# A change to a kernel

A Trainium2 kernel in raw Bass. Each change is traced through the code before it is run; then its result is given, and at the end why.

## The inputs

The reference program's inputs, by name, type and shape:

~~~text
x: float32 [3125, 128]
src: int32 [50000]
dst: int32 [50000]
L0_gnn_gate_w: float32 [256, 1]
L0_gnn_gate_b: float32 [1]
L1_gnn_Wl: float32 [2, 128, 512]
L1_gnn_bl: float32 [2, 512]
L1_gnn_Wr: float32 [2, 128, 512]
L1_gnn_br: float32 [2, 512]
L1_gnn_att: float32 [2, 4, 128]
L1_gnn_bias: float32 [2, 128]
L1_gnn_ln_g: float32 [2, 128]
L1_gnn_ln_b: float32 [2, 128]
L3_gnn_W_self1: float32 [128, 128]
L3_gnn_W_neigh1: float32 [128, 128]
L3_gnn_b1: float32 [128]
L3_gnn_W_self2: float32 [128, 128]
L3_gnn_W_neigh2: float32 [128, 128]
L3_gnn_b2: float32 [128]
~~~

## The kernel

This version passes the check below. Parts that the changes do not touch are left out, as marked.

~~~python
from contextlib import ExitStack, contextmanager
import concourse.bass as bass
from concourse import mybir
F32 = mybir.dt.float32
BF16 = mybir.dt.bfloat16
U16 = mybir.dt.uint16
I32 = mybir.dt.int32
ALU = mybir.AluOpType
ACT = mybir.ActivationFunctionType
P = 128
N = 3125
E = 50000
C = 128
H = 4
LAYERS = 2
NODE_TILES = -(-N // P)
NODES_FULL = N // P
NODES_REST = N - NODES_FULL * P
EDGE_TILES = -(-E // P)
EDGES_FULL = E // P
EDGES_REST = E - EDGES_FULL * P
EDGE_BLOCKS = -(-EDGE_TILES // P)
SLOT_BLOCKS = 4
GROUP = 8
WIDE = 16
HALF = GROUP // 2
SLOTS = -(-(EDGE_TILES + NODE_TILES - 1) // (2 * WIDE)) * 2 * WIDE
SB = SLOTS // SLOT_BLOCKS
ITERS = SLOTS // GROUP
# ... lines 30 to 35 stand in the diff
ACC_BANKS = -(-(SIDE + NODE_TILES * (H + 1)) // BANK)
W_SHIFT = 3
W_NODES = 1 << W_SHIFT
WINDOWS = -(-N // W_NODES)
W_COLS = NODE_TILES * W_NODES
SPARE = 4
WSLOTS = -(-(EDGE_TILES + WINDOWS) // 16) * 16
NEG = -1e30
LN_EPS = 1e-5
SLOPE = 0.2
L0_EPS = 0.1
assert SLOTS % SLOT_BLOCKS == 0 and SB <= P and ACC_BANKS < BANKS and SLOTS >= EDGE_TILES + NODE_TILES - 1
assert SIDE % BANK + NODE_TILES * (H + 1) <= BANK
def rows_of(ap, offset, n):
    return bass.AP(ap.tensor, ap.offset + offset, [[0, P], [1, n]])
def fresh(nc, name):
    return f"{name}_{nc.next_id()}"
def linker(engine, sem):
    count = [0]
    def link(ins):
        count[0] += 1
        ins.then_inc(sem, 1)
        engine.wait_ge(sem, count[0])
    return link
@contextmanager
def phase(nc, **counts):
    s, every = {}, []
    for name, n in counts.items():
        handles = [nc.alloc_semaphore(name=fresh(nc, name)) for _ in range(n or 1)]
        every += handles
        s[name] = handles if n else handles[0]
    with nc.Block() as block:
        yield block, s
    nc.clear_and_free_semaphores(every)
    nc.all_engine_barrier()
def make_slots(nc, c, src, dst, rel_rows, dst_line):
    with ExitStack() as ctx:
        def sb(name, shape, dt=F32):
            return ctx.enter_context(nc.sbuf_tensor(fresh(nc, name), shape, dt))
# ... lines 75 to 84 left out
        first = sb("first", [P, EDGE_BLOCKS])
# ... lines 86 to 102 left out
        ps = ctx.enter_context(nc.psum_tensor(fresh(nc, "slot_ps"), [P, BANKS * BANK], F32))
        PRE, SRC, DST, TIL, USE, REL, ROW, BRK = (k * BANK for k in range(BANKS))
        with phase(nc, pads=0, loads=0, iotas=0, vec=0, pe=0, row_parts=0, rows_out=0, rows_back=0) as (block, s):
            @block.gpsimd
            def _(pool):
                link = linker(pool, s["iotas"])
                link(nc.gpsimd.iota(slot_no[:, :], [[1, SLOTS]], base=0, channel_multiplier=0,
                                    allow_small_or_imprecise_dtypes=True))
                link(nc.gpsimd.iota(tile_id[:, :], [[P, EDGE_BLOCKS]], base=0, channel_multiplier=1,
                                    allow_small_or_imprecise_dtypes=True))
                link(nc.gpsimd.memset(outside[:, :], -5.0))
# ... lines 114 to 236 left out
def norm_relu(nc, c, x, out, gain=None, shift=None, dot=None):
    ACT_TILES = 10
    with ExitStack() as ctx:
# ... lines 240 to 244 left out
        if dot is not None:
            prod = ctx.enter_context(nc.sbuf_tensor(fresh(nc, "prod"), [P, C], F32))
        with phase(nc, stats=0, var=0, std=0, scaled=0, shifted=0, rows=0, vec=0) as (block, s):
            @block.vector
            def _(dve):
# ... lines 250 to 276 left out
                nc.vector.tensor_scalar(mine, mine, 0.0, None, ALU.max).then_inc(s["rows"], 1)
                if dot is not None:
                    dve.wait_ge(s["rows"], 1 + ACT_TILES)
                    for k in range(2):
                        for t in range(NODE_TILES):
                            link(nc.vector.scalar_tensor_tensor(
                                out=prod[:, :], in0=out[:, t, :], scalar=1.0, in1=dot[0][:, k * C:(k + 1) * C],
                                op0=ALU.mult, op1=ALU.mult,
                                accum_out=dot[2][:, t:t + 1] if k else dot[1][:, t, C:C + 1]))
            @block.scalar
            def _(act):
                act.wait_ge(s["vec"], 1)
                nc.scalar.activation(std[:, :], std[:, :], ACT.Sqrt).then_inc(s["std"], 1)
                if gain is not None:
                    for t in range(0, NODE_TILES, 5):
                        act.wait_ge(s["shifted"], t + 5)
                        nc.scalar.activation(out[:, t:t + 5, :], out[:, t:t + 5, :], ACT.Relu)
                    return
                act.wait_ge(s["vec"], 3)
                for t in range(ACT_TILES):
                    nc.scalar.activation(out[:, t, :], x[:, t, :], ACT.Relu, bias=bias[:, t:t + 1],
                                         scale=rstd[:, t:t + 1]).then_inc(s["rows"], 1)
def first_indices(nc, c, idx_ready, group):
    n = group // 2
    for half in range(2):
        nc.vector.tensor_copy(c.idx_now[:, half * n:(half + 1) * n],
                              c.idx[:, half * n:(half + 1) * n]).then_inc(idx_ready[half], 1)
def gather_rows(nc, c, pool, rows, table, s, filled=None):
    group = rows.shape[1]
    n = group // 2
    with pool.Fori(0, SLOTS // group) as i:
        for u in range(group):
            half = u // n
# ... lines 310 to 314 left out
            if filled is not None or u % n == 0:
                pool.sem_inc(s["let_go"], 1)
            nc.gpsimd.indirect_dma_start(
                out=rows[:, u, :], out_offset=None, in_=table,
                in_offset=bass.IndirectOffsetOnAxis(ap=c.idx_now[:, u:u + 1], axis=0),
                compute_op=ALU.bypass if filled is None else ALU.add).then_inc(s["gathered"][u], 16)
def next_indices(nc, c, copy, i, half, idx_ready, group):
    n = group // 2
    copy(c.idx_now[:, half * n:(half + 1) * n],
         c.idx[:, bass.ds((i + 1) * group + half * n, n)]).then_inc(idx_ready[half], 1)
# ... lines 325 to 330 left out
        last = nc.tensor.matmul(acc[:, b * BANK:(b + 1) * BANK], c.zeros[:, 0:P], c.zeros[:, :], start=True, stop=True)
    return last
def spread_rows(sp, rel_rows, spread, s, group):
    n = group // 2
    def load(first_slot, half):
        sp.dma_start(spread[:, half, :], bass.AP(rel_rows.tensor, (first_slot + half * n) * P,
                                                 [[0, P], [1, n * P]])).then_inc(s["spread"][half], 16)
    for half in range(2):
        load(0, half)
    with sp.Fori(0, SLOTS // group) as i:
        for half in range(2):
            sp.wait_ge(s["hot_t"], 2 * i + 1 + half)
            load((i + 1) * group, half)
    for half in range(2):
        sp.wait_ge(s["spread"][half], 16 * (SLOTS // group + 1))
def gat_weights(nc, c, g, layer, Wl, Wr, bl, br, att, bias, ln_g, ln_b):
    with nc.sbuf_tensor(fresh(nc, "prod_w"), [P, C], F32) as prod, nc.sbuf_tensor(fresh(nc, "bl_all"), [P, HC], F32) as bl_all:
        with phase(nc, loads=0, vec=0) as (block, s):
            @block.sync
            def _(sp):
                sp.dma_start(g.w[0][:, 0:HC], Wl[layer, :, :]).then_inc(s["loads"], 16)
                sp.dma_start(g.w[1][:, 0:HC], Wr[layer, :, :]).then_inc(s["loads"], 16)
                sp.dma_start(g.att[:, :], rows_of(att, layer * HC, HC)).then_inc(s["loads"], 16)
                sp.dma_start(bl_all[:, :], rows_of(bl, layer * HC, HC)).then_inc(s["loads"], 16)
                sp.dma_start(g.b_sum[:, 0:HC], rows_of(br, layer * HC, HC)).then_inc(s["loads"], 16)
                sp.dma_start(g.b_out[:, :], rows_of(bias, layer * C, C)).then_inc(s["loads"], 16)
                sp.dma_start(g.gain[:, :], rows_of(ln_g, layer * C, C)).then_inc(s["loads"], 16)
                sp.dma_start(g.shift[:, :], rows_of(ln_b, layer * C, C)).then_inc(s["loads"], 16)
            @block.vector
            def _(dve):
                link = linker(dve, s["vec"])
                dve.wait_ge(s["loads"], 8 * 16)
                link(nc.vector.tensor_tensor(out=g.b_sum[:, 0:HC], in0=g.b_sum[:, 0:HC], in1=bl_all[:, :], op=ALU.add))
                for m in (g.w[0], g.w[1], g.b_sum):
                    for h in range(H):
                        link(nc.vector.scalar_tensor_tensor(
                            out=prod[:, :], in0=m[:, h * C:(h + 1) * C], scalar=SLOPE, in1=g.att[:, h * C:(h + 1) * C],
                            op0=ALU.mult, op1=ALU.mult, accum_out=m[:, HC + h:HC + h + 1]))
                for h in range(H):
                    link(nc.vector.scalar_tensor_tensor(out=g.b_out[:, :], in0=bl_all[:, h * C:(h + 1) * C],
                                                        scalar=1.0 / H, in1=g.b_out[:, :], op0=ALU.mult, op1=ALU.add))
def gat_tables(nc, c, g, h, xl_table):
    U = 5
# ... lines 374 to 382 stand in the diff
                    nc.tensor.transpose(ps[:, TURNED, t % 2, 0:P], h[:, t, :], c.ident[:, :]).then_inc(s["turned"], 1)
                turn(0)
                for t in range(NODE_TILES):
                    if t + 1 < NODE_TILES:
                        turn(t + 1)
                    pe.wait_ge(s["h_t"], t + 1)
                    if t >= 2:
                        pe.wait_ge(s["xl"], t - 1)
                        pe.wait_ge(s["xr"], t - 1)
                    nc.tensor.matmul(ps[:, LEFT, t % 2, :], h_t[:, t % 2, :], g.w[0][:, 0:HC], start=True, stop=True)
                    nc.tensor.matmul(ps[:, RIGHT, t % 2, :], h_t[:, t % 2, :], g.w[1][:, 0:HC], start=True, stop=True)
                    for k in range(2):
                        last = nc.tensor.matmul(ps[:, LINEAR, t % 2, k * H:(k + 1) * H], h_t[:, t % 2, :],
                                                g.w[k][:, HC:XLW], start=True, stop=True)
                    last.then_inc(s["proj"], 1)
            @block.scalar
            def _(act):
                def take_turned(t):
                    act.wait_ge(s["turned"], t + 1)
# ... lines 402 to 454 stand in the diff
                                              in1=g.att[:, h * C:(h + 1) * C], op0=ALU.max, op1=ALU.mult,
                                              accum_out=part[:, h:h + 1])
    return last
# ... lines 458 to 472 stand in the diff
            @block.tensor
            def _(pe):
                with pe.Fori(0, ITERS) as i:
                    tiles = load_tiles(nc, c, i, GROUP)
# ... lines 477 to 535 stand in the diff
        return ap.rearrange("r (b h e) -> r b h e", b=SLOT_BLOCKS, h=H)
    def over_heads(brk):
        return brk.unsqueeze(2).to_broadcast([SB, SLOT_BLOCKS, H, P])
    er, es, run, more, brk_f, brk_b = (part(k) for k in range(6))
    with ExitStack() as ctx:
        carry = ctx.enter_context(nc.sbuf_tensor(fresh(nc, "carry"), [SB, SLOT_BLOCKS * H], F32))
        ends = ctx.enter_context(nc.sbuf_tensor(fresh(nc, "ends"), [SB, SLOT_BLOCKS * H], F32))
        over = ctx.enter_context(nc.sbuf_tensor(fresh(nc, "over"), [H, SLOTS + 2], F32))
        slot_keep = ctx.enter_context(nc.sbuf_tensor(fresh(nc, "slot_keep"), [H, SLOTS], F32))
        ps = ctx.enter_context(nc.psum_tensor(fresh(nc, "soft_ps"), [P, BANKS * BANK], F32))
        with phase(nc, masked=0, turned=0, rows=0, ends=0, slots=0, over=0, carried=0, pick=0, ex=0, vec=0, breaks=0,
                   alpha=0, back=0) as (block, s):
            @block.tensor
            def _(pe):
                for n, e in enumerate((c.e, c.e_self)):
# ... lines 551 to 556 left out
                    last.then_inc(s["turned"], 1)
                pe.wait_ge(s["rows"], 2)
# ... lines 559 to 578 left out
            def _(act):
                nc.scalar.copy(split(brk_f), over_heads(c.brk_before[:, :, :])).then_inc(s["breaks"], 1)
                nc.scalar.copy(split(brk_b), over_heads(c.brk_after[:, :, :])).then_inc(s["breaks"], 1)
                for n, to in enumerate((er, es)):
                    act.wait_ge(s["turned"], n + 1)
                    nc.scalar.copy(to, ps[0:SB, n * ROWS:(n + 1) * ROWS]).then_inc(s["rows"], 1)
# ... lines 585 to 591 left out
            def _(dve):
# ... lines 593 to 626 left out
                dve.wait_ge(s["rows"], 2)
# ... lines 628 to 630 left out
                nc.vector.tensor_tensor(out=er, in0=er, in1=run, op=ALU.subtract).then_inc(s["pick"], 1)
                nc.vector.tensor_tensor(out=es, in0=es, in1=run, op=ALU.subtract).then_inc(s["pick"], 1)
# ... lines 633 to 635 left out
                scan(2, er, brk_f, None, False, total=True)
                scan(3, run, brk_b, c.open_to_end[:, :, :], True)
                link(nc.vector.tensor_tensor(out=run, in0=run, in1=es, op=ALU.add))
                link(nc.vector.reciprocal(run, run))
                nc.vector.tensor_tensor(out=es, in0=er, in1=run, op=ALU.mult)\
                  .then_inc(s["alpha"], 1)
def gat_messages(nc, c, g, xl_table, h, inv_deg):
    HOTS = 4
    with ExitStack() as ctx:
        hot = ctx.enter_context(nc.sbuf_tensor(fresh(nc, "hot_a"), [P, HOTS, H, P], F32))
        plain = ctx.enter_context(nc.sbuf_tensor(fresh(nc, "plain"), [P, 2, HALF, P], F32))
# ... lines 647 to 653 stand in the diff
            @block.scalar
            def _(act):
                with act.Fori(0, ITERS) as i:
                    for half in range(2):
                        for u in range(half * HALF, (half + 1) * HALF):
                            act.wait_ge(s["gathered"][u], 16 * i + 16)
                        next_indices(nc, c, nc.scalar.copy, i, half, s["idx_ready"], GROUP)
            @block.vector
            def _(dve):
                first_indices(nc, c, s["idx_ready"], GROUP)
                dve.sem_inc(s["used"], GROUP)
                dve.sem_inc(s["hot"], GROUP)
                nc.vector.memset(c.e[:, :, H:H + 1], 1.0)
                with dve.Fori(0, ITERS) as i:
                    for u in range(GROUP):
                        half, r = u // HALF, u % HALF
                        if r == 0:
                            dve.wait_ge(s["used"], GROUP * i + u + HALF)
                            dve.wait_ge(s["hot"], GROUP * i + u + HALF)
                            nc.vector.tensor_tensor(
                                out=plain[:, half, :, :], in0=c.iota[:, :].unsqueeze(1).to_broadcast([P, HALF, P]),
                                in1=c.rel[:, bass.ds(i * GROUP + u, HALF)].unsqueeze(2).to_broadcast([P, HALF, P]),
                                op=ALU.is_equal).then_inc(s["plain"], 1)
                            dve.wait_ge(s["plain"], 2 * i + half + 1)
                        dve.wait_ge(s["used"], GROUP * i + u + 1 + GROUP - HOTS)
                        nc.vector.tensor_tensor(
# ... lines 680 to 682 left out
                            .to_broadcast([P, H, P]), op=ALU.mult).then_inc(s["hot"], 1)
            @block.tensor
            def _(pe):
                clear_sums(nc, c, acc).then_inc(s["cleared"], 1)
                pe.wait_ge(s["cleared"], 1)
                with pe.Fori(0, ITERS) as i:
                    tiles = load_tiles(nc, c, i, GROUP)
                    for u in range(GROUP):
                        pe.wait_ge(s["hot"], GROUP * i + u + 1 + GROUP)
                        pe.wait_ge(s["gathered"][u], 16 * i + 16)
                        for k in range(H):
                            nc.tensor.matmul(acc[:, bass.ds(tiles[u] * C, C)], hot[:, u % HOTS, k, :],
                                             c.rows[:, u, k * C:(k + 1) * C], start=False, stop=False,
                                             skip_group_check=True)
                        nc.tensor.matmul(acc[:, bass.ds(tiles[u] * (H + 1) + SIDE, H + 1)], plain[:, u // HALF, u % HALF, :],
                                         c.e[:, bass.ds(i * GROUP + u, 1), :].rearrange("p a h -> p (a h)"),
                                         start=False, stop=False, skip_group_check=True).then_inc(s["used"], 1)
        with phase(nc, vec=0, mixed=0) as (block, s):
            @block.vector
            def _(dve):
                link = linker(dve, s["vec"])
                side = acc[:, SIDE:SIDE + NODE_TILES * (H + 1)].rearrange("p (t k) -> p t k", k=H + 1)
# ... lines 705 to 722 left out
def window_slots(nc, c, src, dst, lo, key, bank, place):
    HALF_W = WSLOTS // 2
    with ExitStack() as ctx:
        def sb(name, shape, dt=F32):
            return ctx.enter_context(nc.sbuf_tensor(fresh(nc, name), shape, dt))
# ... lines 728 to 740 left out
        first = sb("w_first", [P, EDGE_BLOCKS])
# ... lines 742 to 752 left out
        ps = ctx.enter_context(nc.psum_tensor(fresh(nc, "win_ps"), [P, 4, 2, BANK], F32))
        LO, HI, DST, WIN = range(4)
        with phase(nc, pads=0, loads=0, iotas=0, vec=0, pe=0) as (block, s):
            @block.gpsimd
            def _(pool):
                link = linker(pool, s["iotas"])
                link(nc.gpsimd.iota(slot_no[:, :], [[1, WSLOTS]], base=0, channel_multiplier=0,
                                    allow_small_or_imprecise_dtypes=True))
                link(nc.gpsimd.iota(tile_id[:, :], [[P, EDGE_BLOCKS]], base=0, channel_multiplier=1,
                                    allow_small_or_imprecise_dtypes=True))
# ... lines 763 to 849 left out
            def _(act):
                act.wait_ge(s["pe"], 2)
                nc.scalar.copy(lo[:, :].rearrange("p (k s) -> p k s", k=2), ps[:, LO, :, 0:HALF_W])
# ... lines 853 to 868 left out
def count_edges(nc, c, lo, key, bank, place, counts):
    G = 16
    HOTS = 8
    QUAD = 4
    LEAD = BANKS - 2
    with ExitStack() as ctx:
# ... lines 875 to 877 left out
        ps = ctx.enter_context(nc.psum_tensor(fresh(nc, "count_ps"), [P, BANKS * BANK], F32))
# ... lines 879 to 882 left out
        with phase(nc, numbers=0, cleared=0, hot=0, added=0, taken=0) as (block, s):
            @block.gpsimd
            def _(pool):
                nc.gpsimd.iota(numbers[:, :], [[1, W_COLS]], base=0, channel_multiplier=0,
                               allow_small_or_imprecise_dtypes=True).then_inc(s["numbers"], 1)
# ... lines 888 to 890 left out
                dve.sem_inc(s["added"], HOTS)
# ... lines 892 to 901 left out
            def _(pe):
# ... lines 903 to 907 left out
                with pe.Fori(0, WSLOTS // G) as i:
                    now = load(bank, 0, i, mybir.EngineType.PE, (BANKS - 1) * BANK)
# ... lines 910 to 921 left out
            def _(act):
                act.sem_inc(s["taken"], LEAD)
                flat = counts[:, :, :].rearrange("p w c -> p (w c)")
                with act.Fori(0, WSLOTS // G) as i:
                    before = load(bank, BANKS - 1, i, mybir.EngineType.Activation, (BANKS - 1) * BANK)
                    to = load(place, 0, i, mybir.EngineType.Activation, (WINDOWS + SPARE) * W_COLS)
# ... lines 928 to 936 left out
def gate_row(nc, c, h_wide, node_gate, gate_b, gate_src, v_line):
    with nc.sbuf_tensor(fresh(nc, "v_rows"), [NODE_TILES, P], F32) as v_rows, \
            nc.psum_tensor(fresh(nc, "v_ps"), [NODE_TILES, P], F32) as ps:
        with phase(nc, turned=0, copied=0, stored=0) as (block, s):
            @block.tensor
            def _(pe):
                nc.tensor.transpose(ps[:, :], node_gate[:, :], c.ident[:, :]).then_inc(s["turned"], 1)
            @block.vector
            def _(dve):
                nc.vector.tensor_scalar(gate_src[:, :], h_wide[:, :, C], gate_b, None, ALU.add)
                dve.wait_ge(s["turned"], 1)
                nc.vector.tensor_copy(v_rows[:, :], ps[:, :]).then_inc(s["copied"], 1)
            @block.sync
            def _(sp):
                sp.wait_ge(s["copied"], 1)
                sp.dma_start(v_line.rearrange("(t p) -> t p", p=P), v_rows[:, :]).then_inc(s["stored"], 16)
                sp.wait_ge(s["stored"], 16)
def gated_layer(nc, c, counts, counts_line, work, inv, gate_src, v_line, x, h):
# ... lines 955 to 958 left out
    with ExitStack() as ctx:
        wgt = ctx.enter_context(nc.sbuf_tensor(fresh(nc, "wgt"), [P, BUFS, BANK], F32))
        total_v = ctx.enter_context(nc.sbuf_tensor(fresh(nc, "total_v"), [P, BANK], F32))
        v_all, total, sum_t = (work[:, k, :, :] for k in range(3))
        ps = ctx.enter_context(nc.psum_tensor(fresh(nc, "gated_ps"), [P, 3, 2, BANK], F32))
# ... lines 964 to 978 left out
        with phase(nc, v=2, saved=0, tanh=0, exp=0, wgt=0, used=0, added=0, added_v=0, sum_t=0, prod=0, res=0, vec=0)\
                as (block, s):
            @block.sync
            def _(sp):
                for q, (low, size) in enumerate(chunks):
                    if q >= 2:
                        sp.wait_ge(s["tanh"], step(q - 1, 0))
                    sp.dma_start(v_all[:, q % 2, 0:size * W_NODES], rows_of(v_line, low * W_NODES, size * W_NODES))\
                      .then_inc(s["v"][q % 2], 16)
                    sp.dma_start(counts_line[:, low:low + size, :], counts[:, 1 + low:1 + low + size, :])\
                      .then_inc(s["saved"], 16)
                sp.wait_ge(s["saved"], 16 * len(chunks))
# ... lines 991 to 1020 left out
                        nc.gpsimd.tensor_copy(to, wgt[:, n % BUFS, 0:width(n)]).then_inc(s["added"], 1)
# ... lines 1022 to 1052 left out
            def _(dve):
# ... lines 1054 to 1062 left out
                def result(q):
                    tiles = tiles_of(q)
                    own = inv[:, tiles[0]:tiles[-1] + 1]
# ... lines 1066 to 1075 left out
                for q, (low, size) in enumerate(chunks):
                    for k in range(NODE_TILES):
# ... lines 1078 to 1083 left out
                        if by_vector(n):
                            to = total_v[:, 0:width(n)]
# ... lines 1086 to 1101 left out
def dense_layer(nc, c, counts, work, h, inv_deg, x, sage=None, table=None, counts_line=None):
# ... lines 1103 to 1105 left out
    with ExitStack() as ctx:
        cnt = ctx.enter_context(nc.sbuf_tensor(fresh(nc, "cnt"), [P, BUFS, BANK], F32))
        sum_t, h_t, res = (work[:, k, :, :] for k in range(3))
        ps = ctx.enter_context(nc.psum_tensor(fresh(nc, "dense_ps"), [P, 4, 2, BANK], F32))
# ... lines 1110 to 1114 left out
        with phase(nc, cast_a=0, cast_d=0, used=0, summed=0, sum_t=0, turned=0, h_t=0, prod=0, vec=0, res=0,
                   stored=2, restored=len(chunks)) as (block, s):
# ... lines 1117 to 1187 left out
            def _(dve):
                link = linker(dve, s["vec"])
                def result(q):
                    tiles = tiles_of(q)
# ... lines 1192 to 1212 left out
                    else:
                        to = x[:, tiles[0]:tiles[-1] + 1, :]
# ... lines 1215 to 1223 left out
            def _(sp):
# ... lines 1225 to 1228 left out
                if table is not None:
                    for q in range(len(chunks)):
                        tiles = tiles_of(q)
# ... lines 1232 to 1237 left out
def graph_layers(nc, x_in, src, dst, gate_w, gate_b, Wl, bl, Wr, br, att, bias, ln_g, ln_b,
# ... lines 1239 to 1246 left out
    with ExitStack() as ctx, ExitStack() as early:
        def sb(name, shape, dt=F32, within=ctx):
            return within.enter_context(nc.sbuf_tensor(fresh(nc, name), shape, dt))
# ... lines 1250 to 1255 left out
        class c:
            iota = sb("iota", [P, P])
            part = sb("part", [P, 1])
            ident = sb("ident", [P, P])
            ones = sb("ones", [P, P])
            zeros = sb("zeros", [P, BANK], BF16)
        with phase(nc, clear=0, loads=0) as (block, s):
            @block.vector
            def _(dve):
                nc.vector.memset(x[:, :, :], 0.0).then_inc(s["clear"], 1)
            @block.sync
            def _(sp):
                sp.wait_ge(s["clear"], 1)
                sp.dma_start(x[:, 0:NODES_FULL, :], x_in[0:NODES_FULL * P, :].rearrange("(t p) c -> p t c", p=P))\
                  .then_inc(s["loads"], 16)
                sp.dma_start(x[0:NODES_REST, NODES_FULL, :], x_in[NODES_FULL * P:N, :]).then_inc(s["loads"], 16)
                for ap, to in zip((W_self1, W_neigh1, W_self2, W_neigh2), weights):
                    sp.dma_start(to[:, :], ap).then_inc(s["loads"], 16)
                for ap, to in zip((b1, b2), biases):
                    sp.dma_start(to[:, :], rows_of(ap, 0, C)).then_inc(s["loads"], 16)
                sp.wait_ge(s["loads"], 8 * 16)
        with phase(nc, iotas=0) as (block, s):
            @block.gpsimd
            def _(pool):
                link = linker(pool, s["iotas"])
                link(nc.gpsimd.iota(c.iota[:, :], [[1, P]], base=0, channel_multiplier=0,
                                    allow_small_or_imprecise_dtypes=True))
                link(nc.gpsimd.iota(c.part[:, :], [[1, 1]], base=0, channel_multiplier=1,
                                    allow_small_or_imprecise_dtypes=True))
            @block.vector
            def _(dve):
                nc.vector.memset(c.ones[:, :], 1.0)
                nc.vector.memset(c.zeros[:, :], 0.0)
                dve.wait_ge(s["iotas"], 2)
                nc.vector.tensor_scalar(c.ident[:, :], c.iota[:, :], c.part[:, 0:1], None, ALU.is_equal)
        assert E < 1 << 16
        with ExitStack() as part:
# ... lines 1293 to 1295 left out
            flat = tables[:, :, :].rearrange("p k s -> p (k s)")
# ... lines 1297 to 1302 left out
            with ExitStack() as inner:
# ... lines 1304 to 1306 left out
                with phase(nc, loads=0) as (block, s):
                    @block.sync
                    def _(sp):
                        sp.dma_start(gate_w_all[:, :], rows_of(gate_w, 0, 2 * C)).then_inc(s["loads"], 16)
                        sp.dma_start(gate_b_all[:, :], rows_of(gate_b, 0, 1)).then_inc(s["loads"], 16)
                        sp.wait_ge(s["loads"], 32)
# ... lines 1313 to 1316 left out
        c.idx = sb("idx", [P, SLOTS + WIDE], I32, within=early)
        c.idx_now = sb("idx_now", [P, WIDE], I32, within=early)
        c.slot_tile = sb("slot_tile", [1, SLOTS], I32, within=early)
        c.valid = sb("valid", [P, SLOTS], within=early)
        c.invalid_neg = sb("invalid_neg", [P, SLOTS], within=early)
        c.brk_before = sb("brk_before", [SB, SLOT_BLOCKS, P], within=early)
        c.brk_after = sb("brk_after", [SB, SLOT_BLOCKS, P], within=early)
        c.open_from_start = sb("open_from_start", [SB, SLOT_BLOCKS, P], within=early)
        c.open_to_end = sb("open_to_end", [SB, SLOT_BLOCKS, P], within=early)
        c.slot_brk = sb("slot_brk", [H, 2, SLOTS], within=early)
        make_slots(nc, c, src, dst, rel_rows, dst_line)
        norm_relu(nc, c, x, h)
        with ExitStack() as part:
            c.rows = sb("rows", [P, GROUP, XRW], within=part)
# ... lines 1331 to 1338 stand in the diff
                b_out = sb("b_out", [P, C], within=part)
                gain = sb("gain", [P, C], within=part)
                shift = sb("shift_ln", [P, C], within=part)
            for layer in range(LAYERS):
# ... lines 1343 to 1349 stand in the diff
            @block.vector
            def _(dve):
                nc.vector.tensor_tensor(out=x[:, :, :], in0=x[:, :, :], in1=h[:, :, :], op=ALU.add)
        early.close()
        work = sb("work", [P, 3, 2, BANK])
        counts = sb("counts", [P, 1 + WINDOWS, W_COLS], U16)
        norm_relu(nc, c, x, h)
        dense_layer(nc, c, counts, work, h, inv_deg, x, counts_line=counts_line)
        norm_relu(nc, c, x, h)
        for k in range(2):
            dense_layer(nc, c, counts, work, h, inv_deg, x,
# ... lines 1361 to 1364 left out
                def _(sp):
                    if k == 0:
                        sp.dma_start(h[:, :, :], h_table.rearrange("(t p) c -> p t c", p=P)).then_inc(s["moved"], 16)
                        sp.wait_ge(s["moved"], 16)
                    else:
                        sp.dma_start(out[0:NODES_FULL * P, :].rearrange("(t p) c -> p t c", p=P),
                                     x[:, 0:NODES_FULL, :]).then_inc(s["moved"], 16)
                        sp.dma_start(out[NODES_FULL * P:N, :], x[0:NODES_REST, NODES_FULL, :])\
                          .then_inc(s["moved"], 16)
                        sp.wait_ge(s["moved"], 32)
# ... lines 1375 to 1391 left out
~~~

## The check

Each version is built for the chip and then run in the instruction-level simulator with its race detector on. The run must end, and the outputs must be finite and agree with the reference within bounds. A version can fail by a data race, a semaphore race, a deadlock, NaN or inf, wrong values, a read of memory that it has not written, or a refusal by the build. The simulator fills memory that was never written with NaN and refuses most reads of bytes that still belong to an earlier tile. The race detector takes semaphore waits and drains, with what follows from them, as order. Queue order serves between TensorE's matmuls and transposes, except in the row-tile case below; on another engine it does not order a compute instruction's write after an earlier compute instruction's read, whatever the distance. It also counts as data races, when nothing orders them, two engines on one PSUM bank and 32-partition quadrant, reads included; two matmuls from different row tiles of one tiling mode into one bank and quadrant; and two Pool instructions in which different Q7 cores both read or both write the same 16 partitions, the cores being counted from each operand's start partition. A wait on an engine's compute instruction covers its earlier compute instructions. Most reads of SBUF or PSUM bytes last written under another tensor's name are refused, padding included.

## Change 1, to the kernel above

~~~diff
--- before.py
+++ after.py
@@ -30,6 +30,9 @@
 HC = H * C
 XLW = HC + H
 XRW = HC + 2 * H
+HALF_C = HC // 2
+PARTS = 3
+RING = 4
 SIDE = NODE_TILES * C
 BANK = 512
 BANKS = 8
@@ -374,9 +377,16 @@
     with ExitStack() as ctx:
         h_t = ctx.enter_context(nc.sbuf_tensor(fresh(nc, "h_t"), [P, 2, P], F32))
         part = ctx.enter_context(nc.sbuf_tensor(fresh(nc, "self_part"), [P, NODE_TILES, H], F32))
+        own = ctx.enter_context(nc.sbuf_tensor(fresh(nc, "self_e"), [P, NODE_TILES, H], F32))
+        lin_r = ctx.enter_context(nc.sbuf_tensor(fresh(nc, "lin_r"), [P, NODE_TILES, H], F32))
+        lin_l = ctx.enter_context(nc.sbuf_tensor(fresh(nc, "lin_l"), [P, NODE_TILES, H], F32))
+        xl = ctx.enter_context(nc.sbuf_tensor(fresh(nc, "xl_ring"), [P, RING, XLW], F32))
+        xr = ctx.enter_context(nc.sbuf_tensor(fresh(nc, "xr_ring"), [P, RING, XRW], F32))
+        left = ctx.enter_context(nc.sbuf_tensor(fresh(nc, "left_over"), [P, RING, XRW], F32))
         ps = ctx.enter_context(nc.psum_tensor(fresh(nc, "tab_ps"), [P, 4, 2, BANK], F32))
         TURNED, LEFT, RIGHT, LINEAR = range(4)
-        with phase(nc, turned=0, h_t=0, proj=0, xl=0, xr=0, lin=0, z=0, parts=0, z_used=0, stored=0) as (block, s):
+        with phase(nc, turned=0, h_t=0, proj=0, xl=0, xr=0, lin=0, z=0, parts=0, z_used=0, stored=RING, gap=0,
+                   first=0, left=0, second=0, third=0) as (block, s):
             @block.tensor
             def _(pe):
                 def turn(t):
@@ -402,53 +412,92 @@
                     if t >= 2:
                         act.wait_ge(s["proj"], t - 1)
                     nc.scalar.copy(h_t[:, t % 2, :], ps[:, TURNED, t % 2, 0:P]).then_inc(s["h_t"], 1)
+                def second_part(t):
+                    act.wait_ge(s["left"], t + 1)
+                    nc.scalar.copy(g.xr3[:, t, 1, :], left[:, t % RING, :]).then_inc(s["second"], 1)
+                LAG = 2
                 take_turned(0)
                 for t in range(NODE_TILES):
                     if t + 1 < NODE_TILES:
                         take_turned(t + 1)
                     act.wait_ge(s["proj"], t + 1)
-                    nc.scalar.copy(g.xl[:, t, 0:HC], ps[:, LEFT, t % 2, :]).then_inc(s["xl"], 1)
+                    if t >= RING:
+                        act.wait_ge(s["stored"][t % RING], 16 * (t // RING))
+                        act.wait_ge(s["z"], t - RING + 1)
+                    nc.scalar.copy(xl[:, t % RING, 0:HC], ps[:, LEFT, t % 2, :]).then_inc(s["xl"], 1)
+                    act.wait_ge(s["xr"], t + 1)
+                    nc.scalar.copy(g.xr3[:, t, 0, :], xr[:, t % RING, :]).then_inc(s["first"], 1)
+                    if t >= LAG:
+                        second_part(t - LAG)
+                for t in range(NODE_TILES - LAG, NODE_TILES):
+                    second_part(t)
             @block.gpsimd
             def _(pool):
                 for t in range(NODE_TILES):
                     pool.wait_ge(s["xl"], t + 1)
                     pool.wait_ge(s["xr"], t + 1)
                     pool.wait_ge(s["z_used"], t + 1)
-                    nc.gpsimd.tensor_tensor(out=c.rows[:, t % U, 0:HC], in0=g.xl[:, t, 0:HC], in1=g.xr[:, t, 0:HC],
-                                            op=ALU.add).then_inc(s["z"], 1)
+                    nc.gpsimd.tensor_tensor(out=c.rows[:, t % U, 0:HC], in0=xl[:, t % RING, 0:HC],
+                                            in1=xr[:, t % RING, 0:HC], op=ALU.add).then_inc(s["z"], 1)
+                    pool.wait_ge(s["first"], t + 1)
+                    if t >= RING:
+                        pool.wait_ge(s["second"], t - RING + 1)
+                        pool.wait_ge(s["third"], t - RING + 1)
+                    nc.gpsimd.tensor_tensor(out=left[:, t % RING, :], in0=xr[:, t % RING, :], in1=g.xr3[:, t, 0, :],
+                                            op=ALU.subtract).then_inc(s["left"], 1)
             @block.vector
             def _(dve):
                 def scores_of(t):
                     dve.wait_ge(s["z"], t + 1)
                     relu_scores(nc, g, c.rows[:, t % U, :], part[:, t, :]).then_inc(s["z_used"], 1)
+                def third_part(t):
+                    dve.wait_ge(s["second"], t + 1)
+                    nc.vector.tensor_tensor(out=g.xr3[:, t, 2, :], in0=left[:, t % RING, :], in1=g.xr3[:, t, 1, :],
+                                            op=ALU.subtract).then_inc(s["third"], 1)
                 dve.sem_inc(s["z_used"], U)
+                nc.vector.memset(xr[:, :, HC:XLW], 0.0).then_inc(s["gap"], 1)
+                dve.wait_ge(s["gap"], 1)
                 LAG = 2
                 for t in range(NODE_TILES):
                     dve.wait_ge(s["proj"], t + 1)
-                    nc.vector.tensor_copy(g.xl[:, t, HC:XLW], ps[:, LINEAR, t % 2, 0:H]).then_inc(s["lin"], 1)
-                    nc.vector.tensor_tensor(out=g.xr[:, t, HC:XLW], in0=ps[:, LINEAR, t % 2, H:2 * H],
+                    if t >= RING:
+                        dve.wait_ge(s["stored"][t % RING], 16 * (t // RING))
+                        dve.wait_ge(s["left"], t - RING + 1)
+                    nc.vector.tensor_copy(xl[:, t % RING, HC:XLW], ps[:, LINEAR, t % 2, 0:H]).then_inc(s["lin"], 1)
+                    nc.vector.tensor_copy(lin_l[:, t, :], ps[:, LINEAR, t % 2, 0:H])
+                    nc.vector.tensor_tensor(out=lin_r[:, t, :], in0=ps[:, LINEAR, t % 2, H:2 * H],
                                             in1=g.b_sum[:, HC:XLW], op=ALU.add)
-                    nc.vector.tensor_tensor(out=g.xr[:, t, 0:HC], in0=ps[:, RIGHT, t % 2, :],
+                    nc.vector.tensor_tensor(out=xr[:, t % RING, XRW - H:XRW], in0=ps[:, LINEAR, t % 2, H:2 * H],
+                                            in1=g.b_sum[:, HC:XLW], op=ALU.add)
+                    nc.vector.tensor_tensor(out=xr[:, t % RING, 0:HC], in0=ps[:, RIGHT, t % 2, :],
                                             in1=g.b_sum[:, 0:HC], op=ALU.add).then_inc(s["xr"], 1)
                     if t >= LAG:
                         scores_of(t - LAG)
+                        third_part(t - LAG)
                 for t in range(NODE_TILES - LAG, NODE_TILES):
                     scores_of(t)
-                own = g.xr[:, :, XLW:XRW]
+                    third_part(t)
+                link = linker(dve, s["parts"])
                 dve.wait_ge(s["z_used"], U + NODE_TILES)
                 dve.wait_ge(s["xr"], NODE_TILES)
-                nc.vector.tensor_tensor(out=own, in0=g.xl[:, :, HC:XLW], in1=g.xr[:, :, HC:XLW], op=ALU.add)\
-                  .then_inc(s["parts"], 1)
-                dve.wait_ge(s["parts"], 1)
-                nc.vector.scalar_tensor_tensor(out=own, in0=part[:, :, :], scalar=1.0 - SLOPE, in1=own,
-                                               op0=ALU.mult, op1=ALU.add)
+                dve.wait_ge(s["lin"], NODE_TILES)
+                dve.wait_ge(s["third"], NODE_TILES)
+                link(nc.vector.tensor_tensor(out=own[:, :, :], in0=lin_l[:, :, :], in1=lin_r[:, :, :], op=ALU.add))
+                link(nc.vector.scalar_tensor_tensor(out=own[:, :, :], in0=part[:, :, :], scalar=1.0 - SLOPE,
+                                                    in1=own[:, :, :], op0=ALU.mult, op1=ALU.add))
+                for k in range(PARTS):
+                    to = g.xr3[:, :, k, HC:XLW]
+                    link(nc.vector.tensor_copy(to, own[:, :, :]))
+                    if k + 1 < PARTS:
+                        link(nc.vector.tensor_tensor(out=own[:, :, :], in0=own[:, :, :], in1=to, op=ALU.subtract))
             @block.sync
             def _(sp):
                 for t in range(NODE_TILES):
                     sp.wait_ge(s["xl"], t + 1)
                     sp.wait_ge(s["lin"], t + 1)
-                    sp.dma_start(xl_table[t * P:(t + 1) * P, :], g.xl[:, t, :]).then_inc(s["stored"], 16)
-                sp.wait_ge(s["stored"], 16 * NODE_TILES)
+                    sp.dma_start(xl_table[t * P:(t + 1) * P, :], xl[:, t % RING, :]).then_inc(s["stored"][t % RING], 16)
+                for r in range(RING):
+                    sp.wait_ge(s["stored"][r], 16 * len(range(r, NODE_TILES, RING)))
 def relu_scores(nc, g, z, part):
     for h in range(H):
         last = nc.vector.scalar_tensor_tensor(out=z[:, h * C:(h + 1) * C], in0=z[:, h * C:(h + 1) * C], scalar=0.0,
@@ -458,15 +507,30 @@
 def gat_scores(nc, c, g, rel_rows, xl_table):
     PSB = 4
     with ExitStack() as ctx:
-        hot_t = ctx.enter_context(nc.sbuf_tensor(fresh(nc, "hot_ta"), [P, 2, HALF * P], F32))
+        hot_t = ctx.enter_context(nc.sbuf_tensor(fresh(nc, "hot_ta"), [P, 2, HALF * P], BF16))
         spread = ctx.enter_context(nc.sbuf_tensor(fresh(nc, "spread_a"), [P, 2, HALF * P], BF16))
         part = ctx.enter_context(nc.sbuf_tensor(fresh(nc, "edge_part"), [P, GROUP, H], F32))
-        ps = ctx.enter_context(nc.psum_tensor(fresh(nc, "xr_ps"), [P, PSB, 2, BANK], F32))
+        side = ctx.enter_context(nc.sbuf_tensor(fresh(nc, "side"), [P, GROUP, 2 * H], F32))
+        lin = ctx.enter_context(nc.sbuf_tensor(fresh(nc, "lin"), [P, GROUP, H], F32))
+        ps = ctx.enter_context(nc.psum_tensor(fresh(nc, "xr_ps"), [P, PSB, BANK], F32))
+        side_ps = ctx.enter_context(nc.psum_tensor(fresh(nc, "side_ps"), [P, 2, BANK], F32))
         assert PSB == HALF
-        with phase(nc, used=0, let_go=0, gathered=GROUP, spread=2, hot_t=0, xr=0, placed=0, parts=0) as (block, s):
+        rows = c.rows[:, :, 0:XLW]
+        with phase(nc, idx_ready=0, used=0, let_go=0, gathered=GROUP, spread=2, hot_t=0, z=0, side=0, lin=0, added=0,
+                   parts=0, scored=0) as (block, s):
             @block.gpsimd
             def _(pool):
-                gather_rows(nc, c, pool, c.rows[:, :, 0:XLW], xl_table, s, filled=s["placed"])
+                with pool.Fori(0, ITERS) as i:
+                    for u in range(GROUP):
+                        if u % 2 == 0:
+                            pool.wait_ge(s["idx_ready"], GROUP // 2 * i + u // 2 + 1)
+                        pool.wait_ge(s["used"], GROUP * i + u + 1)
+                        pool.wait_ge(s["lin"], GROUP * i + u + 1)
+                        pool.sem_inc(s["let_go"], 1)
+                        nc.gpsimd.indirect_dma_start(
+                            out=rows[:, u, :], out_offset=None, in_=xl_table,
+                            in_offset=bass.IndirectOffsetOnAxis(ap=c.idx_now[:, u:u + 1], axis=0),
+                            compute_op=ALU.bypass).then_inc(s["gathered"][u], 16)
             @block.sync
             def _(sp):
                 spread_rows(sp, rel_rows, spread, s, GROUP)
@@ -477,59 +541,97 @@
                     for u in range(GROUP):
                         if u % HALF == 0:
                             pe.wait_ge(s["hot_t"], 2 * i + 1 + u // HALF)
-                        pe.wait_ge(s["placed"], GROUP * i + u + 1)
-                        left = hot_t[:, u // HALF, u % HALF * P:(u % HALF + 1) * P]
-                        xr = g.xr[:, bass.ds(tiles[u], 1), :].rearrange("p a c -> p (a c)")
-                        for k in range(2):
-                            last = nc.tensor.matmul(ps[:, u % PSB, k, 0:XRW // 2], left,
-                                                    xr[:, k * XRW // 2:(k + 1) * XRW // 2], start=True, stop=True)
-                        last.then_inc(s["xr"], 1)
+                        pe.wait_ge(s["used"], GROUP * i + u + 1 + GROUP - PSB)
+                        hot = hot_t[:, u // HALF, u % HALF * P:(u % HALF + 1) * P]
+                        for n in range(PARTS):
+                            nc.tensor.matmul(ps[:, u % PSB, :], hot,
+                                             g.xr3[:, bass.ds(tiles[u], 1), n, 0:HC].rearrange("p a c -> p (a c)"),
+                                             start=n == 0, stop=False, skip_group_check=True)
+                        if u % HALF == 0:
+                            pe.wait_ge(s["side"], 2 * i + u // HALF + 1)
+                        for n in range(PARTS):
+                            nc.tensor.matmul(side_ps[:, u // HALF, u % HALF * 2 * H:(u % HALF + 1) * 2 * H], hot,
+                                             g.xr3[:, bass.ds(tiles[u], 1), n, HC:XRW].rearrange("p a c -> p (a c)"),
+                                             start=n == 0, stop=n == PARTS - 1)
+                        pe.wait_ge(s["gathered"][u], 16 * i + 16)
+                        nc.tensor.matmul(ps[:, u % PSB, HALF_C:HC], c.ident[:, :], rows[:, u, HALF_C:HC],
+                                         start=False, stop=True, skip_group_check=True).then_inc(s["z"], 1)
             @block.scalar
             def _(act):
-                act.sem_inc(s["placed"], PSB)
+                act.sem_inc(s["side"], 2)
+                act.sem_inc(s["lin"], GROUP)
                 with act.Fori(0, ITERS) as i:
                     for u in range(GROUP):
-                        if u % 2 == 0:
-                            act.wait_ge(s["used"], GROUP * i + u + 2)
-                            nc.scalar.copy(c.idx_now[:, u:u + 2], c.idx[:, bass.ds(i * GROUP + u, 2)])
-                        act.wait_ge(s["xr"], GROUP * i + u + 1)
-                        nc.scalar.copy(c.e_self[:, bass.ds(i * GROUP + u, 1), :].rearrange("p a h -> p (a h)"),
-                                       ps[:, u % PSB, 1, XRW // 2 - H:XRW // 2])
-                        nc.scalar.copy(c.rows[:, u, :].rearrange("p (k w) -> p k w", k=2),
-                                       ps[:, u % PSB, :, 0:XRW // 2]).then_inc(s["placed"], 1)
+                        if u % HALF == 0:
+                            act.wait_ge(s["scored"], 2 * i + u // HALF + 1)
+                        act.wait_ge(s["gathered"][u], 16 * i + 16)
+                        nc.scalar.copy(lin[:, u, :], rows[:, u, HC:XLW]).then_inc(s["lin"], 1)
+                        if u % 2 == 1:
+                            nc.scalar.copy(c.idx_now[:, u - 1:u + 1], c.idx[:, bass.ds((i + 1) * GROUP + u - 1, 2)])\
+                              .then_inc(s["idx_ready"], 1)
+                        if u % HALF == HALF - 1:
+                            act.wait_ge(s["z"], GROUP * i + u + 1)
+                            half = u // HALF
+                            now = side[:, half * HALF:(half + 1) * HALF, :]
+                            nc.scalar.copy(now.rearrange("p a c -> p (a c)"), side_ps[:, half, 0:HALF * 2 * H])\
+                              .then_inc(s["side"], 1)
+                            act.wait_ge(s["side"], 2 * i + half + 3)
+                            nc.scalar.copy(c.e_self[:, bass.ds(i * GROUP + half * HALF, HALF), :], now[:, :, 0:H])
             @block.vector
             def _(dve):
                 def one_hot(spread_count, half, placed):
                     dve.wait_ge(s["spread"][half], spread_count)
                     if placed is not None:
-                        dve.wait_ge(s["xr"], placed)
+                        dve.wait_ge(s["z"], placed)
                     nc.vector.tensor_scalar(hot_t[:, half, :], spread[:, half, :], c.part[:, 0:1], None,
                                             ALU.is_equal).then_inc(s["hot_t"], 1)
+                for k in range(GROUP // 2):
+                    nc.vector.tensor_copy(c.idx_now[:, 2 * k:2 * k + 2], c.idx[:, 2 * k:2 * k + 2])\
+                      .then_inc(s["idx_ready"], 1)
                 dve.sem_inc(s["used"], GROUP)
+                dve.sem_inc(s["scored"], 2)
                 one_hot(16, 0, None)
                 one_hot(16, 1, None)
-                one_hot(32, 0, HALF)
+                def head(z, u, h):
+                    return nc.vector.scalar_tensor_tensor(
+                        out=rows[:, u, h * C:(h + 1) * C], in0=z, scalar=0.0, in1=g.att[:, h * C:(h + 1) * C],
+                        op0=ALU.max, op1=ALU.mult, accum_out=part[:, u, h:h + 1])
+                def sum_linear(i, half):
+                    now = slice(half * HALF, (half + 1) * HALF)
+                    dve.wait_ge(s["side"], 2 * i + half + 3)
+                    dve.wait_ge(s["lin"], GROUP * i + (half + 1) * HALF + GROUP)
+                    nc.vector.tensor_tensor(out=lin[:, now, :], in0=lin[:, now, :], in1=side[:, now, H:2 * H],
+                                            op=ALU.add).then_inc(s["parts"], 1)
+                def combine(i, half):
+                    now = slice(half * HALF, (half + 1) * HALF)
+                    dve.wait_ge(s["used"], GROUP * i + (half + 1) * HALF + GROUP)
+                    dve.wait_ge(s["parts"], 2 * i + half + 1)
+                    nc.vector.scalar_tensor_tensor(
+                        out=c.e[:, bass.ds(i * GROUP + half * HALF, HALF), 0:H], in0=part[:, now, :],
+                        scalar=1.0 - SLOPE, in1=lin[:, now, :], op0=ALU.mult, op1=ALU.add).then_inc(s["scored"], 1)
                 def scores_of_group(i, last):
-                    def combine(u):
-                        dve.wait_ge(s["parts"], GROUP * i + u + 1)
-                        nc.vector.scalar_tensor_tensor(
-                            out=c.e[:, bass.ds(i * GROUP + u, 1), 0:H], in0=part[:, u:u + 1, :], scalar=1.0 - SLOPE,
-                            in1=c.rows[:, u:u + 1, HC:XLW], op0=ALU.mult, op1=ALU.add).then_inc(s["used"], 1)
                     for u in range(GROUP):
-                        dve.wait_ge(s["used"], GROUP * i + u + 1)
-                        dve.wait_ge(s["gathered"][u], 16 * i + 16)
-                        relu_scores(nc, g, c.rows[:, u, :], part[:, u, :]).then_inc(s["parts"], 1)
-                        if u > 0:
-                            combine(u - 1)
+                        half = u // HALF
+                        dve.wait_ge(s["z"], GROUP * i + u + 1)
+                        nc.vector.tensor_tensor(out=rows[:, u, 0:HALF_C], in0=ps[:, u % PSB, 0:HALF_C],
+                                                in1=rows[:, u, 0:HALF_C], op=ALU.add).then_inc(s["added"], 1)
                         if u % HALF == HALF - 1 and not last:
-                            one_hot(16 * i + 32 + 16 * (u // HALF), 1 - u // HALF, GROUP * i + u // HALF * HALF + GROUP)
-                    combine(GROUP - 1)
+                            one_hot(16 * i + 32, half, GROUP * i + u + 1)
+                        for h in range(2, H):
+                            head(ps[:, u % PSB, h * C:(h + 1) * C], u, h)
+                        if u % HALF == HALF - 1:
+                            sum_linear(i, half)
+                        dve.wait_ge(s["added"], GROUP * i + u + 1)
+                        head(rows[:, u, 0:C], u, 0)
+                        head(rows[:, u, C:2 * C], u, 1).then_inc(s["used"], 1)
+                        if u % HALF == HALF - 1:
+                            combine(i, half)
                 with dve.Fori(0, ITERS - 1) as i:
                     scores_of_group(i, False)
                 scores_of_group(ITERS - 1, True)
 def gat_softmax(nc, c, scratch):
     ROWS = SLOT_BLOCKS * H * P
-    flat = scratch.rearrange("p t c -> p (t c)")
+    flat = scratch.rearrange("p t n c -> p (t n c)").bitcast(F32)
     def part(k):
         return flat[0:SB, k * ROWS:(k + 1) * ROWS]
     def split(ap):
@@ -647,7 +749,11 @@
         share = ctx.enter_context(nc.sbuf_tensor(fresh(nc, "share"), [P, NODE_TILES * H], F32))
         acc = ctx.enter_context(nc.psum_tensor(fresh(nc, "acc1"), [P, BANKS * BANK], F32))
         assert HOTS == HALF
-        with phase(nc, idx_ready=2, used=0, let_go=0, gathered=GROUP, hot=0, plain=0, cleared=0) as (block, s):
+        with phase(nc, idx_ready=2, used=0, let_go=0, gathered=GROUP, hot=0, plain=0, cleared=0, own=0) as (block, s):
+            @block.sync
+            def _(sp):
+                sp.dma_start(g.xl, xl_table.rearrange("(t p) c -> p t c", p=P)).then_inc(s["own"], 16)
+                sp.wait_ge(s["own"], 16)
             @block.gpsimd
             def _(pool):
                 gather_rows(nc, c, pool, c.rows[:, :, 0:XLW], xl_table, s)
@@ -1331,8 +1437,9 @@
             c.e = sb("e", [P, SLOTS, H + 1], within=part)
             c.e_self = sb("e_self", [P, SLOTS, H], within=part)
             class g:
-                xl = sb("xl", [P, NODE_TILES, XLW], within=part)
-                xr = sb("xr", [P, NODE_TILES, XRW], within=part)
+                xr3 = sb("xr3", [P, NODE_TILES, PARTS, XRW], BF16, within=part)
+                xl = xr3[:, :, :, :].rearrange("p t n c -> p (t n c)").bitcast(F32)[:, 0:NODE_TILES * XLW]\
+                    .rearrange("p (t c) -> p t c", c=XLW)
                 w = [sb(f"w{k}", [P, XLW], within=part) for k in range(2)]
                 att = sb("att_all", [P, HC], within=part)
                 b_sum = sb("b_sum", [P, XLW], within=part)
@@ -1343,7 +1450,7 @@
                 gat_weights(nc, c, g, layer, Wl, Wr, bl, br, att, bias, ln_g, ln_b)
                 gat_tables(nc, c, g, h, xl_tables[layer])
                 gat_scores(nc, c, g, rel_rows, xl_tables[layer])
-                gat_softmax(nc, c, g.xr)
+                gat_softmax(nc, c, g.xr3)
                 gat_messages(nc, c, g, xl_tables[layer], h, inv_deg)
                 norm_relu(nc, c, h, h, gain=g.gain[:, :], shift=g.shift[:, :])
         with phase(nc, vec=0) as (block, s):
~~~

### Trace

1. The hunks, in order.
- Constants: HALF_C=256, PARTS=3, RING=4.
- `gat_tables` buffers: `own`, `lin_r`, `lin_l`, and four-slot rings `xl`, `xr`, `left`. `stored` becomes four semaphores; `gap`, `first`, `left`, `second`, `third` are new.
- `gat_tables` bodies: ACT, Pool and DVE split each xr row into three bf16 parts in `g.xr3`. SP stores from the ring.
- `gat_scores` buffers: `hot_t` becomes BF16; `side` and `lin` are new; PSUM is `ps` (4 banks) and `side_ps` (2 banks). The gather is a plain copy, and `idx_ready` is a single semaphore.
- `gat_scores` bodies: new PE, ACT and DVE bodies with `z`, `side`, `lin`, `added`, `parts`, `scored`.
- `gat_softmax`: the scratch is a bitcast of `xr3`.
- `gat_messages`: SP reloads `g.xl` from the table.
- `class g`: `xr3` replaces `xl` and `xr`; `g.xl` is an fp32 view of it.

2. Sizes. NODE_TILES=25, SLOTS=416, ITERS=52, SB=104. Old `xl`+`xr` take 51600+52000=103600 B per partition; `xr3` takes 25·3·520·2=78000, so 25600 B are freed. `gat_tables` gains 3·400+8256+8320+8320=26096 B and holds about 27520 with `h_t` and `part`. Old `gat_messages` held 8192+4096+400=12688 B on top of the larger tables, equivalent to 38288 here. Space fits. The fp32 view of `xr3` has 19500 elements; softmax needs 6·2048=12288 and `g.xl` needs 25·516=12900. Both fit, and both are under the tensor's own name.

3. Who writes every byte of an `xr` slot? Columns 0:512 come from the RIGHT add, 512:516 from the zero memset followed by `dve.wait_ge(s["gap"], 1)`, and 516:520 from `xr[:, t % RING, XRW - H:XRW]`. The last add carries the `xr` increment and covers the earlier ones. The full-row reads by ACT and Pool are initialised.

4. Ring reuse at t=4. DVE waits `stored[0]`≥16 and `left`≥1. Left(0) follows z(0) on Pool and waited for `first`≥1, so all three readers of xr slot 0 are covered. ACT waits `stored[0]`≥16 and `z`≥1 before rewriting xl slot 0. At t=24 the `stored[0]` wait is 96, and exactly six DMAs of slot 0 came before. Each slot has its own semaphore, as the Trainium skill's DMA page asks. Pool rewrites `left` after `second` and `third` ≥ t-3. The final waits are 16·7 for r=0 and 16·6 for the others, which match 25 tiles.

5. Can ACT, Pool and DVE block each other? ACT at t waits xr(t). DVE issues xr(t) before third(t-2). Third(t-2) waits second(t-2), which ACT issues in its trip t after xr(t). Second(t-2) waits left(t-2), which needs only first(t-2) and older parts. `z_used` starts at 5. At t=24, and in the two tail trips, the same order holds. No cycle.

6. The end of `gat_tables`: `third`≥25 orders all three writers of `xr3`. `xr`≥25 covers the `lin_l` and `lin_r` writes, which precede that increment. The rewriting of columns 512:516 is linked at every step. Own then lies in 512:516 and linear in 516:520, which matches `now[:, :, 0:H]` for `e_self` and `side[:, now, H:2 * H]` for the linear part. Three bf16 residues carry about 24 bits, and a bf16 one-hot is exact. Values hold.

7. PE accumulation in `gat_scores`. The n=0 matmul with start=True covers the whole bank `u % PSB`, n=1 and n=2 add, and the fp32 identity matmul adds the gathered columns 256:512, whose bits are set. DVE adds columns 0:256 itself. In `side_ps`, each start clears bits of the bank but no data. Per the Trainium skill's PSUM page, finished neighbour columns keep their values, and each group's three matmuls are consecutive. Results are right.

8. PSUM banks. At u=4, i=0, PE waits `used`≥9, so slot 0's heads are done reading bank 0. Waiting on head 1 covers the earlier add and heads 2 and 3. For `side_ps`, i=1 half 0, PE needs `side`≥3, given by ACT's copy of half 0. ACT reads after `z`≥4, which covers the side matmuls. There is no bank conflict. Each DVE instruction has at most one PSUM input.

9. Rows. Pool at i=1, u=0 waits `used`≥9 and `lin`≥9, so DVE, ACT's linear copy and PE's identity read (through `z`) are all past. Heads 0 and 1 wait `added`. Heads 2 and 3 overwrite columns 256:512 after `z`, which is after PE read them.

10. Write after read on one engine. Does ACT's `e_self` read of `side` precede ACT's next write of that half? For half 0 the next write waits z(i+1,3). PE there needed `used` for (i,7), whose head follows `sum_linear(i,1)`, which waited for lin(i,7), issued on ACT after that read. Half 1 closes through (i+1,3). DVE's `part`: z(i+1,0) needed used(i,4), after combine(i,0); z(i+1,4) needed used(i+1,0), after combine(i,1). ACT rewrites `lin` only after `scored` of that half. All ordered.

11. One-hots. DVE at (i,3) waits `spread[0]`≥16i+32 and `z`≥8i+4, then writes `hot_t` half 0, all of whose readers have ended. The count reaches 2+2·51=104, which is SP's last wait, 2·51+2. `sum_linear` needs `side`≥2i+half+3, and ACT gives it after its waits for `scored`, `gathered` and z, none of which needs the `used` increment that follows this `sum_linear`. No deadlock.

12. `idx_ready` has increments from two engines: four DVE copies, then ACT. Could Pool's wait for 2 at i=0 be met by copy 0 plus ACT's first increment? ACT reaches that increment only after `act.wait_ge(s["scored"], 2 * i + u // HALF + 1)`, met by DVE's `dve.sem_inc(s["scored"], 2)`, issued after all four copies. Pool also waits `used`≥1, whose `sem_inc` is likewise after them. Under the stated rule that a wait on an engine's compute instruction covers its earlier compute instructions, the four increments are first. The Trainium skill's PSUM page warns that a sequencer-only increment need not signal completion, so this edge rests on how the detector counts `sem_inc`. Numerically, ACT's increment also needs a full gather first. From i=1 only ACT increments: the wait for 4i+1 matches 4+4(i-1)+1.

13. Index data: ACT overwrites a pair after both `gathered` waits. The last read reaches column 423 of 432, the range `next_indices` also reads.

14. `gat_messages`: `g.xl` is loaded after softmax's phase has ended, and nothing else in that phase touches `xr3`. SP waits for 16, and the phase barrier precedes the mixing. The table is 25·128 rows as stored; its declaration is left out.

15. Weighing. No certain fault was found. The riskiest access is Pool's use of `c.idx_now` under the shared `idx_ready`, closed by the `scored` and `used` increments that DVE issues after its copies. If that edge is not counted, the failure would be a semaphore race. The forecast is a pass.

Verdict before the run: it passes the check (chance of passing: 66 in 100).

### Result

The version failed with a semaphore race.

~~~text
SemaphoreRace: Activation (I-6408) increments semaphore 100:idx_ready_5817 from 4 to 5 and is not ordered after Pool (I-5872)'s wait for it >= 2, which can be met by DVE (I-6488) (incremented it to 2) and also by this update: on hardware the wait may pass after either.
~~~

## Trying a fix

Pool's wait for 2 is the one at i=0, u=2; DVE's second copy into `c.idx_now` meets it. Activation's step from 4 to 5 is its first `idx_ready` increment, at i=0, u=1. Before it, Activation waits only for `scored`, met by `dve.sem_inc(s["scored"], 2)`, and for gathers 0 and 1, which Pool issues after its wait for 1. A bare `sem_inc` does not show that DVE's copies have completed, so the increment follows neither the wait for 2 nor copy 2. Step 12 left exactly this edge open. The change set it off by sharing one `idx_ready` between both engines. Every increment of Activation must follow all four copies. One wait for 4 before its loop supplies that, also for Pool's waits for 3 and 4.

~~~diff
--- before.py
+++ after.py
@@ -561,4 +561,5 @@
                 act.sem_inc(s["side"], 2)
                 act.sem_inc(s["lin"], GROUP)
+                act.wait_ge(s["idx_ready"], GROUP // 2)
                 with act.Fori(0, ITERS) as i:
                     for u in range(GROUP):
~~~

GROUP // 2 is 4, exactly the number of DVE copies, and Activation cannot add before this wait, so increments 5 and up follow the first four. Later counts come from Activation alone, in order. The copies wait for nothing in this phase, so no deadlock arises, and no space is added. The recounted `used`, `lin`, `side`, `scored` and `gathered` waits hold; the remaining risk is a fault that appears only later, in the softmax or message phases. Chance of passing: 88 in 100.

The patched version passed the check.

The pass confirms that the added wait for `idx_ready` 4 suffices; the patched version was not run on a chip. It cures the fault: the scalar engine's updates now follow all four completed copies. A vector-engine wait for 4 before its `sem_inc` of `scored` would supply the same order; that version was not run. "Every increment of Activation must follow all four copies" is too strict: an increment may instead follow the Pool wait that does not count it.

## Why change 1 failed

For a wait for at least a count, an uncounted increment is safe when ordered after the wait, or after the increments that the wait counted. It races when ordered after neither and the wait can also be met by it. The second way is what the patch supplies. That a standalone `sem_inc` supplies no such order follows the Trainium skill's PSUM page: it can fire while earlier engine work is in flight.

Two engines on one semaphore are not the objection. In `gat_messages`, `first_indices` on DVE and `next_indices` on ACT raise the same `idx_ready` semaphores, but ACT first waits for the gathers of the same half. Those should follow Pool's waits for `idx_ready`, which stand in the left-out lines 310 to 314 of `gather_rows`, if anywhere. Before the change `gat_scores` had no `idx_ready` semaphore: ACT alone wrote `c.idx_now` there, ahead of its `placed` increments.

On a chip. DVE's short copies would have to outlast two gathers, at roughly 2 µs fixed cost per DMA. The order is missing, but harm is improbable and not run.

The trace in hindsight. Step 12 found the place and asked the right question, then answered it wrongly, though with a doubt. It leaned on `dve.sem_inc(s["scored"], 2)` being "issued after all four copies", and stretched the rule about waits on an engine's instruction to a standalone increment. It cited the warning against this and set it aside as a matter of how the detector counts.

Its remark that ACT's increment "also needs a full gather first" orders too little. Pool waits for `idx_ready` only under `if u % 2 == 0`, so the gathers for `u` of 0 and 1 both follow the wait for 1, and copies 1 to 3, counted from 0 as in step 12, remain unordered. Listing who increments `idx_ready`, and which completion joins the two engines, would have shown the gap.

Step 15 wrongly called the edge closed by the `scored` and `used` increments, while naming the right failure as the alternative. The recounted numbers of steps 2, 4, 8, 10 and 11 hold, and the patched version leaves those lines as they are.

To carry over. When a prologue on one engine and a loop on another both raise one semaphore, check that each early wait is ordered before the second engine's first increment, or that completions rather than a standalone `sem_inc` order the first engine's increments before it. A wait by the second engine for the prologue's full count supplies that order.
